# A change to a kernel

A Trainium2 kernel in raw Bass. Each change is traced through the code before it is run; then its result is given, and at the end why.

## The inputs

From the reference program:

~~~python
kernel_name = 'mk_seq_postln_d1_jaxref_r4_702da6'
_drawn_inputs = setup_inputs
def setup_inputs(seed: int=0):
    np.random.seed(seed)
    _w = jnp.asarray
    def _L0_attn_setup():
        import jax, jax.numpy as jnp
        import numpy as np
        B, T, D = (4, 512, 256)
        def ste_sign(x):
            return jax.lax.stop_gradient(jnp.sign(x) - x) + x
        key = jax.random.key(seed)
        kx, kq, kk, kv = jax.random.split(key, 4)
        return {'x': jax.random.normal(kx, (B, T, D), dtype=jnp.float32), 'bv_q': jax.random.normal(kq, (D,), dtype=jnp.float32) * 0.02, 'bv_k': jax.random.normal(kk, (D,), dtype=jnp.float32) * 0.02, 'bv_v': jax.random.normal(kv, (D,), dtype=jnp.float32) * 0.02}
    _L0_attn_in = _L0_attn_setup()
    def _L0_ffn_setup():
        import math
        import jax, jax.numpy as jnp
        import numpy as np
        CAPACITY_FACTOR = 1.25
        key = jax.random.key(seed)
        ks = jax.random.split(key, 5)
        B, S, H, F, E = (4, 1024, 256, 256, 32)
        scale_in = 1.0 / math.sqrt(H)
        scale_mid = 1.0 / math.sqrt(F)
        return {'x': jax.random.normal(ks[0], (B, S, H), dtype=jnp.float32), 'w_router': jax.random.normal(ks[1], (H, E), dtype=jnp.float32) * scale_in, 'w_gate': jax.random.normal(ks[2], (E, H, F), dtype=jnp.float32) * scale_in, 'w_up': jax.random.normal(ks[3], (E, H, F), dtype=jnp.float32) * scale_in, 'w_down': jax.random.normal(ks[4], (E, F, H), dtype=jnp.float32) * scale_mid}
    _L0_ffn_in = _L0_ffn_setup()
    _d = {'L0_attn_x': _L0_attn_in['x'], 'L0_attn_bv_q': _L0_attn_in['bv_q'], 'L0_attn_bv_k': _L0_attn_in['bv_k'], 'L0_attn_bv_v': _L0_attn_in['bv_v'], 'L0_ffn_w_router': _L0_ffn_in['w_router'], 'L0_ffn_w_gate': _L0_ffn_in['w_gate'], 'L0_ffn_w_up': _L0_ffn_in['w_up'], 'L0_ffn_w_down': _L0_ffn_in['w_down']}
    _x0 = _d['L0_attn_x']
    _d['L0_attn_x'] = jax.random.normal(jax.random.fold_in(jax.random.key(seed), 1), (4, 2048, 256), dtype=_x0.dtype)
    del _x0
    return _d
def setup_inputs(seed=0):
    import zlib
    import numpy as np
    out = dict(_drawn_inputs(seed))
    spreads = {}
    factors = {}
    for name, (base, spread) in spreads.items():
        noise = np.random.default_rng([zlib.crc32(name.encode()), seed]).standard_normal(out[name].shape)
        drawn = base * np.exp(spread * noise) if base else spread * noise
        out[name] = jnp.asarray(drawn.astype(out[name].dtype))
    for name, factor in factors.items():
        out[name] = (out[name] * factor).astype(out[name].dtype)
    return out
~~~

## The kernel

This version passes the check below. Parts that the changes do not touch are left out, as marked.

~~~python
from contextlib import ExitStack
import numpy as np
import concourse.bass as bass
from concourse import mybir
ALU = mybir.AluOpType
ACT = mybir.ActivationFunctionType
AX_X = mybir.AxisListType.X
F32 = mybir.dt.float32
F32R = mybir.dt.float32r
BF16 = mybir.dt.bfloat16
U32 = mybir.dt.uint32
P = 128
EPS = 1e-5
MASKED = -30000.0
SKIP = 65536.0
NOBODY = 1 << 20
GT = 4
GQ = GT * P
WRING = 5
SB = 4
PV = SB
SUM = {0: (4, 4), 1: (13, 13), 2: (23, 24), 3: (40, 40)}
STATS = {3: 1, 0: 6, 1: 17, 2: 25}
NORM = {3: (6, 6, 7, 7), 0: (10, 11, 11, 11), 1: (21, 22, 23, 23), 2: (30, 31, 31, 32)}
TURN = {3: 5, 0: 11, 1: 20, 2: 29}
COPY = {3: 9, 0: 14, 1: 23, 2: 33}
ROUTE = {3: 6, 0: 12, 1: 24, 2: 30}
LCOPY = {3: 9, 0: 16, 1: 28, 2: 34}
LTURN = {3: 6, 0: 13, 1: 26, 2: 31}
PICK = {3: 9, 0: 16, 1: 29, 2: 33}
COUNT = {3: 8, 0: 17, 1: 28, 2: 34}
EXPS = {3: 14, 0: 18, 1: 31, 2: 35}
PLACE = {3: 11, 0: 20, 1: 30, 2: 38}
GATE = {3: (14, 15), 0: (18, 19), 1: (30, 30), 2: (37, 39)}
AHEAD = (0, 1)
SIGN = {2: 0, 3: 17, 0: 25, 1: 37}
PREP = {2: 6, 3: 17, 0: 35, 1: 36}
QUERY = {2: 7, 3: 20, 0: 26, 1: 39}
KEY = {1: (1, 3), 2: (8, 10), 3: (24, 24), 0: (31, 33)}
VHIGH = {2: 13, 3: 26, 0: 34, 1: 39}
def kernel_body(nc, x, bv_q, bv_k, bv_v, w_router, w_gate, w_up, w_down, out):
    B, T, D = x.shape
    E, _, F = w_gate.shape
    NT = B * T // P
    NG = T // GQ
    DC, FC = D // P, F // P
    N_TOK = B * T
    CAP = -(-5 * N_TOK // (4 * E))
    ROW = D + 2
    CT = -(-CAP // P)
    CFULL = CAP // P
    CREST = CAP - CFULL * P
    SLOTS = E * CAP
    ZR = 2
    assert NG == 4 and DC == 2 and FC == 2 and NT == 64 and CREST > 0 and E == 32
    STEPS = [(g, j) for g in range(NG) for j in range(GT * g + GT)]
    OFF = [0, 4, 12, 24]
    NS = len(STEPS)
    END = [OFF[g] + GT * g + GT for g in range(NG)]
    U = 4
    assert (E - 4) % U == 0
    out_rows = out.rearrange("b t d -> (b t) d")
    buf = nc.dram_tensor("expert_rows", [SLOTS, ROW], F32)
    buf_rows = buf.ap()
    with ExitStack() as ctx:
        def sb(name, shape, dt):
            return ctx.enter_context(nc.sbuf_tensor(name, shape, dt))
        def sem(name):
            return ctx.enter_context(nc.semaphore(name))
        ps = ctx.enter_context(nc.psum_tensor("ps", [P, 8, 512], F32))
        ident = sb("ident", [P, P], F32)
        identb = sb("identb", [P, P], BF16)
        tri = sb("tri", [P, P], BF16)
        onesb = sb("onesb", [P, P], BF16)
        maskb = sb("maskb", [P, P], BF16)
        iota_d = sb("iota_d", [P, GT, E], F32)
        tok = sb("tok", [P, GT], U32)
        mhalf = sb("mhalf", [P, GT], F32)
        mone = sb("mone", [P, GT], F32)
        eps4 = sb("eps4", [P, 1], F32)
        bvec = sb("bvec", [P, 2, DC], F32)
        bsgn = sb("bsgn", [P, 2, DC], F32)
        bv_row = sb("bv_row", [P, D], F32)
        qk_sgn = sb("qk_sgn", [P, DC], F32)
        w_r = sb("w_r", [P, DC, E], F32)
        spare = sb("spare", [P, 1], F32)
        xall = sb("xall", [P, NT, D], F32)
        v_hl = sb("v_hl", [P, 2, T // P, D], F32R)
        sgn = sb("sgn", [P, DC, GT, P], BF16)
        q_t = sb("q_t", [P, NG, DC, GQ], BF16)
        k_t = sb("k_t", [P, DC, T], BF16)
        a_buf = sb("a_buf", [P, FC * CAP], F32)
        hl_ring = sb("hl_ring", [P, 2, WRING, GQ], F32R)
# ... lines 94 to 110 left out
        UR = 2 * U
        raw = xall[:, 0:6 * UR, :].rearrange("p (s k) f -> p s k f", k=6)
        WK = 5
        w_h, w_l = (v_hl[:, n, 0:WK * 3, :].rearrange("p (s k) f -> p s k f", s=3) for n in range(2))
        r_flat = hl_ring[:, :, :, :].rearrange("p a r t -> p (a r t)")
        XN = DC * 2 * CAP
        x_h, x_l = (r_flat[:, n * 2 * XN:(n + 1) * 2 * XN].rearrange("p (s k t) -> p s k t", s=2, t=2 * CAP)
                    for n in range(2))
        HN = FC * CAP
# ... lines 120 to 125 left out
        RO = CT * ROW
# ... lines 127 to 131 left out
        v_f32 = z[:, :, :, :].rearrange("p a t d -> p (a t) d")[:, 0:GT, :]
        zst = sb("zst", [P, CT, 6], F32)
        zmv = sb("zmv", [P, 3, CT, 2], F32)
        zrs = sb("zrs", [P, 3, 4, CT], F32)
        zq = sb("zq", [P, 5, CT], F32)
        NIDS = 2 * U
        ids = sb("ids", [P, NIDS, CT], U32)
        o_s = (alone[:, 0, 0:CT, :], alone[:, 1, 0:CT, :], o_third[:, :, :])
        x_in = [sem(f"x_in{q}") for q in range(NG)]
        bvec_in = sem("bvec_in")
        bv_row_in = sem("bv_row_in")
        w_r_in = sem("w_r_in")
        zero_step = sem("zero_step")
        zero_out = sem("zero_out")
        consts = sem("consts")
        consts_step = sem("consts_step")
        table_ready = sem("table_ready")
        bsgn_ready = sem("bsgn_ready")
        bv_row_ready = sem("bv_row_ready")
        qksgn_ready = sem("qksgn_ready")
        sgn_ready = sem("sgn_ready")
# ... lines 153 to 158 left out
        sgn_turned = sem("sgn_turned")
        qt_ready = sem("qt_ready")
        qt_in = sem("qt_in")
        kt_ready = sem("kt_ready")
        key_first = sem("key_first")
# ... lines 164 to 224 left out
        def atleast(eng, s, value, settle=False):
            if isinstance(value, int) and value <= 0:
                return
            if settle and not isinstance(value, int):
                value = eng.to_reg(value)
                eng.wait_ge(consts, 11)
            eng.wait_ge(s, value)
        block = ctx.enter_context(nc.Block(no_gpsimd_drain=True))
        M0, M1 = 6, 7
        RN = 8
        logits = ps[:, M0, 0:GT * E].rearrange("p (i e) -> p i e", e=E)
        own_pos, over = (ps[:, M0, (GT + n) * E:(GT + n) * E + GT] for n in range(2))
        def x1_by_act(G, tiles):
            return G * GT + (min(tiles, GT // 2) if isinstance(G, int) and G == B * NG - 1 else tiles)
        def tiles_of(e):
            return range(CFULL + e % 2)
        def tiles_to(e):
            return (2 * CFULL + 1) * (e // 2) + CFULL * (e % 2)
        def stored(e):
            return 16 * sum(len(tiles_of(o)) for o in range(e % 3, e + 1, 3))
        def turned_cols(e):
            return (e % 2) * CAP, (e % 2) * CAP + CAP
        def sums(e, t):
            if e == E - 1 and t == 1:
                return ps[:, 0, 0:D]
            return ps[:, 6 + t // 2, (t % 2) * D:(t % 2 + 1) * D]
        def rest_cols(e):
            return (0, CREST) if e % 2 else (CFULL * P, CAP)
        def own_cols(e):
            return (CREST, CAP) if e % 2 else (0, CFULL * P)
        def cols(k):
            g, j = STEPS[k]
            return g, j, max(0, j - GT * g) * P
        @block.sync
        def _(sp):
            def load_x(b, q):
                src = x[b, q * GQ:(q + 1) * GQ, :].rearrange("(i p) d -> p i d", p=P)
                sp.dma_start(xall[:, bass.ds(b * (T // P) + GT * q, GT), :], src).then_inc(x_in[q], 16)
            load_x(0, 0)
            sp.dma_start(bv_row[:, :], bv_v.partition_broadcast(P)).then_inc(bv_row_in, 16)
            for n, v in enumerate((bv_q, bv_k)):
                sp.dma_start(bvec[:, n, :], v.rearrange("(c p) -> p c", p=P),
                             allow_slow_non_contiguous=True).then_inc(bvec_in, 16)
            load_x(0, 1)
            sp.dma_start(w_r[:, :, :], w_router.rearrange("(c p) e -> p c e", p=P)).then_inc(w_r_in, 16)
            for q in range(2, NG):
                load_x(0, q)
            sp.wait_ge(zero_step, 3)
            zrows = buf_rows.rearrange("(n p r) w -> n p (r w)", p=P, r=ZR)
            for n in range(SLOTS // (P * ZR)):
                sp.dma_start(zrows[n], zero).then_inc(zero_out, 16)
            def store_alone(G, par):
                atleast(sp, alone_ready, G + 1)
                dst = out_rows[bass.ds(G * GQ, GQ), :].rearrange("(i p) d -> p i d", p=P)
                sp.dma_start(dst, alone[:, par, :, :]).then_inc(alone_out[par], 16)
            def turn_signs(b, q):
                sp.wait_ge(sgn_ready, b * NG + q + 1)
                sp.wait_ge(scores_ready, (b - 1) * NS + min(NS, OFF[3] + GT * q + GT))
                sp.dma_start(q_t[:, q, :, :].rearrange("p c (i t) -> p (c i) t", t=P),
                             sgn[:, :, :, :].rearrange("p c i d -> p (c i d)"), transpose=True).then_inc(qt_in, 16)
            def next_x(b, q):
                sp.wait_ge(v_ready, (b - 1) * NG + q + 1)
                sp.wait_ge(sgn_ready, (b - 1) * NG + q + 1)
                load_x(b, q)
            for b in range(1, B):
                G = (b - 1) * NG
# ... lines 291 to 304 left out
            def load_raw(e):
                for n, w in enumerate((w_gate, w_up, w_down)):
                    sp.dma_start(raw[:, e % UR, 2 * n:2 * n + 2, :],
                                 w[e].rearrange("(c p) f -> p c f", p=P)).then_inc(raw_in[e % UR], 16)
            turn_signs(B - 1, 2)
            store_alone((B - 1) * NG - 1, (NG - 1) % 2)
            for e in range(U):
                sp.wait_ge(res_ready, 6 * (e + 1))
                load_raw(e)
            turn_signs(B - 1, 3)
            def load_xs(e):
                rows = buf_rows[e * CAP:e * CAP + CFULL * P, :]
                sp.dma_start(xs[:, e % U, 0:CFULL, :], rows.rearrange("(i p) w -> p i w", p=P))\
                    .then_inc(xs_in[e % U], 16)
            def load_ids(e):
                o = e % NIDS
                sp.dma_start(ids[:, o, 0:CFULL],
                             buf_rows[e * CAP:e * CAP + CFULL * P, D + 1:D + 2].bitcast(U32)
                             .rearrange("(i p) w -> p (i w)", p=P), allow_slow_non_contiguous=True).then_inc(ids_in[o], 16)
                if e % 2:
                    for h in range(2):
                        rows = buf_rows[(e - 1 + h) * CAP + CFULL * P:(e + h) * CAP, D + 1:D + 2].bitcast(U32)
                        sp.dma_start(ids[h * CREST:(h + 1) * CREST, o, CFULL:CT], rows,
                                     allow_slow_non_contiguous=True).then_inc(ids_in[o], 16)
            def load_rest(m):
                for h in range(2):
                    e = 2 * m + h
                    sp.dma_start(xs[h * CREST:(h + 1) * CREST, m % U, CFULL, :],
                                 buf_rows[e * CAP + CFULL * P:(e + 1) * CAP, :]).then_inc(rest_in[m % U], 16)
# ... lines 334 to 369 left out
        def _(pool):
# ... lines 371 to 396 left out
            def values_signed(b, q):
                atleast(pool, x_in[q], (b + 1) * 16, settle=True)
                atleast(pool, v_ready, b * NG + q, settle=True)
                g_.tensor_tensor(v_f32, xall[:, bass.ds(b * (T // P) + GT * q, GT), :],
                                 bv_row[:, :].unsqueeze(1).broadcast_to([P, GT, D]), ALU.mult).then_inc(vs_ready, 1)
            def values_low(b, q):
                sl = slice(GT * q, GT * q + GT)
                atleast(pool, vh_ready, b * NG + q + 1, settle=True)
                g_.tensor_tensor(v_hl[:, 1, sl, :], v_f32, v_hl[:, 0, sl, :].bitcast(F32), ALU.subtract)\
                    .then_inc(v_ready, 1)
# ... lines 407 to 425 left out
            def rows_alone(G, half, par):
                atleast(pool, rstd_step, G * RN + RN, settle=True)
                atleast(pool, x1_ready, x1_by_act(G, GT), settle=True)
                atleast(pool, alone_out[par], half * 16, settle=True)
                g_.tensor_tensor(alone[:, par, :, :], xrow[:, par, :, 0:D],
                                 small[:, 5, :].unsqueeze(2).broadcast_to([P, GT, D]), ALU.mult)\
                    .then_inc(alone_ready, 1)
            def token_numbers(G, par):
                g_.tensor_copy(xrow[:, par, :, D + 1].bitcast(U32), tok[:, :]).then_inc(tok_step, 1)
                atleast(pool, tok_step, G * 2 + 1, settle=True)
                g_.tensor_scalar(tok[:, :], tok[:, :], float(GQ), None, ALU.add).then_inc(tok_step, 1)
                atleast(pool, tok_step, G * 2 + 2, settle=True)
            def scatter(G, par):
                atleast(pool, gate_ready, G + 1, settle=True)
                atleast(pool, slot_ready, G + 1, settle=True)
                for i in range(GT):
                    g_.indirect_dma_start(
                        out=buf_rows, out_offset=bass.IndirectOffsetOnAxis(ap=slot[:, par, i:i + 1], axis=0),
                        in_=xrow[:, par, i, :], in_offset=None, bounds_check=SLOTS - 1,
                        oob_is_err=False).then_inc(scattered[par], 16)
            def batch(b, first, last):
                n = b * NG
                if not first:
                    rstd(n - 1, 1)
                    values_low(b, 1)
                    rows_alone(n - 1, 2 * b - 1, 1)
                    token_numbers(n - 1, 1)
                rstd(n, 0)
                values_signed(b, 2)
                values_low(b, 2)
                rows_alone(n, 2 * b, 0)
                token_numbers(n, 0)
                if not first:
                    scatter(n - 1, 1)
                rstd(n + 1, 1)
                values_signed(b, 3)
                if first:
                    pool.wait_ge(zero_out, 16 * (SLOTS // (P * ZR)))
                rows_alone(n + 1, 2 * b, 1)
                token_numbers(n + 1, 1)
                scatter(n, 0)
                rstd(n + 2, 0)
                values_low(b, 3)
                if not last:
                    values_signed(b + 1, 0)
                rows_alone(n + 2, 2 * b + 1, 0)
                token_numbers(n + 2, 0)
                scatter(n + 1, 1)
                if not last:
                    values_low(b + 1, 0)
                    pool.wait_ge(gate_step, 3 * (n + 2) + 2)
                    values_signed(b + 1, 1)
                if not last:
                    scatter(n + 2, 0)
            pool.wait_ge(consts, 11)
            pool.wait_ge(bv_row_ready, 1)
            pool.wait_ge(x_in[0], 16)
            g_.tensor_tensor(v_f32[:, 0:1, :], xall[:, 0:1, :], bv_row[:, :].unsqueeze(1), ALU.mult)\
                .then_inc(vs_first, 1)
            pool.wait_ge(key_first, 1)
            g_.tensor_tensor(v_f32[:, 1:GT, :], xall[:, 1:GT, :],
                             bv_row[:, :].unsqueeze(1).broadcast_to([P, GT - 1, D]), ALU.mult).then_inc(vs_ready, 1)
            pool.wait_ge(v_first, 1)
            pool.wait_ge(v_ready, 1)
            values_signed(0, 1)
            values_low(0, 1)
            batch(0, True, False)
            for b in range(1, B - 1):
                batch(b, False, False)
            batch(B - 1, False, True)
            last = (B - 1) * NG
            def second_rstd(R, n):
                e, p = R * U + n, n % 2
                ct, q = CFULL + p, e % 3
                pool.wait_ge(zmv_ready, tiles_to(e + 1))
                g_.tensor_scalar(zrs[:, q, 0, 0:ct], zmv[:, q, 0:ct, 1], EPS / 4, None, ALU.add).then_inc(zr_step, 1)
                g_.tensor_tensor(zrs[:, q, 3, 0:ct], zmv[:, q, 0:ct, 0], mone[:, 0:ct], ALU.mult).then_inc(zr_step, 1)
                pool.wait_ge(zr_step, 3 * e + 2)
                g_.tensor_tensor(zrs[:, q, 1, 0:ct], zrs[:, q, 0, 0:ct], mhalf[:, 0:ct], ALU.pow)\
                    .then_inc(zr_step, 1)
                pool.wait_ge(zr_step, 3 * e + 3)
                g_.tensor_tensor(zrs[:, q, 2, 0:ct], zrs[:, q, 3, 0:ct], zrs[:, q, 1, 0:ct], ALU.mult)\
                    .then_inc(zrs_ready, 1)
            def store(R, n, tiles):
                e, p = R * U + n, n % 2
                pool.wait_ge(ids_in[e % NIDS], 16 * (1 + 2 * p) * (e // NIDS + 1))
# ... lines 512 to 529 left out
            def turn(R, n):
                if n >= 3:
                    store(R, n - 3, range(1))
                if n >= 2:
                    second_rstd(R, n - 2)
                if n >= 3:
                    store(R, n - 3, tiles_of(n - 3)[1:])
# ... lines 537 to 544 left out
            RL = (E - 4) // U
            turn(RL, 3)
            store(RL, 1, range(1))
            second_rstd(RL, 2)
            store(RL, 1, tiles_of(1)[1:])
            store(RL, 2, tiles_of(2))
            store(RL, 3, tiles_of(3))
            for o in range(E - 3, E):
                pool.wait_ge(os_out[o % 3], stored(o))
        @block.scalar
        def _(act):
            s_ = nc.scalar
            act.wait_ge(consts, 11)
            s_.activation(spare[:, :], spare[:, :], ACT.Sigmoid).then_inc(table_ready, 1)
            def signs(b, q):
                act.wait_ge(x_in[q], (b + 1) * 16)
                if b > 0:
                    atleast(act, qt_in, 16 * ((b - 1) * NG + q))
                atleast(act, sgn_turned, min(b * NG + q, NG))
                s_.activation(sgn[:, :, :, :].rearrange("p c i d -> p i c d"),
                              xall[:, bass.ds(b * (T // P) + GT * q, GT), :].rearrange("p i (c d) -> p i c d", d=P),
                              ACT.Sign)\
                    .then_inc(sgn_ready, 1)
            def values_high(b, q):
                act.wait_ge(vs_ready, b * NG + q + 1)
                atleast(act, pv_done, (b - 1) * NS + OFF[3] + GT * q + GT)
                s_.activation(v_hl[:, 0, GT * q:GT * q + GT, :], v_f32, ACT.Copy).then_inc(vh_ready, 1)
            def weights(b, k):
                g, j, lo = cols(k)
                n = b * NS + k
                act.wait_ge(scores_ready, n + 1)
                atleast(act, pv_done, n - WRING + 1)
                s_.activation(hl_ring[:, 0, k % WRING, lo:GQ], ps[:, k % SB, lo:GQ], ACT.Sigmoid, scale=0.25)\
                    .then_inc(ah_ready, 1)
                s_.activation(ps[:, k % SB, lo:GQ], ps[:, k % SB, lo:GQ], ACT.Sigmoid, scale=0.25)\
                    .then_inc(a_ready, 1)
            def normalise(G, turn, par, tiles=range(GT)):
                act.wait_ge(rstd_step, G * RN + 4)
                atleast(act, scattered[par], turn * 16 * GT)
                for i in tiles:
                    s_.activation(xrow[:, par, i, 0:D], res[par][:, i, :], ACT.Identity,
                                  bias=small[:, 7, i:i + 1], scale=small[:, 1, i:i + 1]).then_inc(x1_ready, 1)
            def copy_x1t(G, chunks=range(DC)):
                act.wait_ge(x1_turned, G + 1)
                atleast(act, lgt_done, G)
                for c in chunks:
                    s_.activation(x1_t[:, c, :], ps[:, M0 + c, :], ACT.Copy).then_inc(x1t_ready, 1)
            def copy_lgt(G):
                act.wait_ge(lgt_done, G + 1)
                atleast(act, logits_done, G)
                s_.activation(lg_t[:, :], ps[:, M0, 0:P], ACT.Copy).then_inc(lgt_ready, 1)
            def gates(G):
                act.wait_ge(below_ready, G + 1)
                atleast(act, gate_ready, G)
                s_.activation(sg[:, 0, :, :], below[:, :, :], ACT.Sigmoid).then_inc(sg_ready, 1)
                s_.activation(sg[:, 1, :, :], below[:, :, :], ACT.Sigmoid, scale=-1.0).then_inc(sg_ready, 1)
            def high_weights(R, n):
                e, s, p = R * U + n, (R * U + n) % UR, n % 2
                act.wait_ge(raw_in[s], 48 * (e // UR + 1))
                atleast(act, y_done, tiles_to(e - 2) if e > 2 else 0)
                atleast(act, wl_ready, e - 2)
                s_.activation(w_h[:, e % 3, :, :], raw[:, s, 0:WK, :], ACT.Copy).then_inc(wh_ready, 1)
            def batch(b, first, last):
                for k in range(NS):
                    weights(b, k)
                    for g in (3, 0, 1, 2):
                        if g == 3 and first:
                            continue
                        bb = b - 1 if g == 3 else b
                        turn = 2 * b + {3: -1, 0: 0, 1: 0, 2: 1}[g]
                        for i in range(GT):
                            if k == NORM[g][i]:
                                normalise(bb * NG + g, turn, g % 2, range(i, i + 1))
                        if k == COPY[g]:
                            copy_x1t(bb * NG + g)
                        if k == LCOPY[g]:
                            copy_lgt(bb * NG + g)
                        if k == EXPS[g]:
                            gates(bb * NG + g)
                    if first and k == 0:
                        signs(0, 1)
                    if first and k == 5:
                        values_high(0, 1)
                    for q in range(NG):
                        if q in AHEAD and last:
                            continue
                        bb = b + 1 if q in AHEAD else b
                        if k == (max(SIGN[q], 4) if first else SIGN[q]):
                            signs(bb, q)
                        if k == VHIGH[q]:
                            values_high(bb, q)
                    if last and k in (NS - 4, NS - 2):
                        act.wait_ge(pv_done, (B - 1) * NS + OFF[3] + 2 * WK)
                        high_weights(0, (k - NS + 4) // 2)
            signs(0, 0)
            act.wait_ge(bvec_in, 32)
            s_.activation(bsgn[:, :, :], bvec[:, :, :], ACT.Sign).then_inc(bsgn_ready, 1)
            act.wait_ge(bv_row_in, 16)
            s_.activation(bv_row[:, :], bv_row[:, :], ACT.Sign).then_inc(bv_row_ready, 1)
            act.wait_ge(qksgn_ready, 1)
            act.wait_ge(qt_ready, 1)
            s_.activation(k_t[:, 0, 0:GQ], q_t[:, 0, 0, :], ACT.Copy, scale=qk_sgn[:, 0:1]).then_inc(kt_ready, 1)
            act.wait_ge(vs_first, 1)
            s_.activation(v_hl[:, 0, 0:1, :], v_f32[:, 0:1, :], ACT.Copy).then_inc(vh_first, 1)
            batch(0, True, False)
            for b in range(1, B - 1):
                batch(b, False, False)
            batch(B - 1, False, True)
            act.wait_ge(table_ready, 1)
            s_.activation(spare[:, :], spare[:, :], ACT.Exp).then_inc(table_ready, 1)
            normalise(B * NG - 1, 2 * B - 1, 1, range(GT // 2))
            copy_x1t(B * NG - 1, range(1))
            copy_lgt(B * NG - 1)
            act.wait_ge(below_ready, B * NG)
            act.wait_ge(gate_ready, B * NG - 1)
            s_.activation(quot[:, :, :], below[:, :, :], ACT.Exp).then_inc(exp_ready, 1)
            act.wait_ge(table_ready, 2)
            s_.activation(spare[:, :], spare[:, :], ACT.Silu).then_inc(table_ready, 1)
            for par in range(2):
                act.wait_ge(scattered[par], 16 * GT * B * NG // 2)
            act.dma_start(xs[0:CREST, 0, CFULL, :], buf_rows[CFULL * P:CAP, :]).then_inc(rest_in[0], 16)
            def high_x(R, n):
                e, p = R * U + n, n % 2
                act.wait_ge(xs_turned, e + 1)
                lo, hi = turned_cols(e)
                atleast(act, gu_done, FC * (e - 2))
                atleast(act, xl_ready, e - 2)
                if p == 0:
                    s_.activation(x_h[:, e // 2 % 2, :, 0:CFULL * P + P], ps[:, 0:DC, 0:CFULL * P + P], ACT.Copy)\
                        .then_inc(xh_ready, 1)
                else:
                    s_.activation(x_h[:, e // 2 % 2, :, hi - CFULL * P:hi], ps[:, 0:DC, 0:CFULL * P], ACT.Copy)\
                        .then_inc(xh_ready, 1)
            def silu(R, n, f):
                e = R * U + n
                act.wait_ge(gu_done, FC * e + f + 1)
                atleast(act, hp_ready if f == 0 else h_ready, e)
                s_.activation(act_s[:, f, :], ps[:, 2 + 2 * f, 0:CAP], ACT.Silu).then_inc(silu_ready, 1)
            def high_hidden(R, n):
                e, p = R * U + n, n % 2
                lo, hi = own_cols(e)
                act.wait_ge(hp_ready, e + 1)
                atleast(act, y_done, tiles_to(e - 1) if e > 1 else 0)
                s_.activation(act_q[:, e % U, :], ps[:, 3, slice(*rest_cols(e))], ACT.Copy).then_inc(hr_ready, 1)
                s_.activation(act_r[:, p, 0, :], ps[:, 3, lo:hi], ACT.Copy).then_inc(hh_ready, 1)
            def second_norm(R, n):
                e, p = R * U + n, n % 2
                act.wait_ge(zrs_ready, e + 1)
                q = e % 3
                if e >= 3:
                    act.wait_ge(os_out[q], stored(e - 3))
                for t in tiles_of(e)[e == E - 1:]:
                    s_.activation(o_s[q][:, t, :], z[:, q, t, :], ACT.Identity,
                                  bias=zrs[:, q, 2, t:t + 1], scale=zrs[:, q, 1, t:t + 1]).then_inc(os_ready, 1)
            def turn(R, n, ahead=True):
                if ahead and n >= 1:
                    high_weights(R, n + 1)
                silu(R, n, 0)
                if ahead:
                    high_x(R, n + 1)
                high_hidden(R, n)
                if n >= 2:
                    second_norm(R, n - 2)
                silu(R, n, 1)
            act.wait_ge(xs_turned, 1)
            s_.activation(x_h[:, 0, 0, 0:CT * P], ps[:, 0, 0:CT * P], ACT.Copy).then_inc(xh_ready, 1)
            turn(0, 0)
            turn(0, 1)
# ... lines 713 to 717 left out
            RL = (E - 4) // U
            turn(RL, 2)
            turn(RL, 3, ahead=False)
            act.wait_ge(table_ready, 3)
            s_.activation(spare[:, :], spare[:, :], ACT.Sqrt).then_inc(table_ready, 1)
            second_norm(RL, 2)
            act.wait_ge(zmv_ready, tiles_to(E))
            s_.activation(zq[:, 1, :], zmv[:, (E - 1) % 3, :, 1], ACT.Sqrt, bias=eps4[:, 0:1]).then_inc(root_ready, 1)
            second_norm(RL, 3)
        @block.tensor
        def _(pe):
            mm = nc.tensor.matmul
            def keep_warm(n, bank=0, moving=q_t[:, 0, 0, :]):
                for _ in range(n):
                    mm(ps[:, bank, 0:moving.shape[-1]], onesb[:, :], moving, start=True, stop=True)
            def scores(b, k):
                g, j, lo = cols(k)
                n = b * NS + k
                if j == 0:
                    if b == 0:
                        pe.wait_ge(qt_ready, g + 1)
                    else:
                        pe.wait_ge(qt_in, 16 * ((b - 1) * NG + g + 1))
                if j == GT * g:
                    if n == 0:
                        pe.wait_ge(key_first, 1)
                    pe.wait_ge(kt_ready, DC * (b * NG + g + 1) - 1)
                atleast(pe, al_ready, n - SB + 1)
                o = ps[:, k % SB, lo:GQ]
                diag = j >= GT * g
                for c in range(DC):
                    last = mm(o, k_t[:, c, j * P:(j + 1) * P], q_t[:, g, c, lo:GQ],
                              start=(c == 0), stop=(c == DC - 1 and not diag))
                if diag:
                    last = mm(ps[:, k % SB, lo:lo + P], identb[:, :], maskb[:, :], start=False, stop=True)
                last.then_inc(scores_ready, 1)
            def values(b, k):
# ... lines 755 to 772 left out
                last.then_inc(pv_done, 1)
            def turn_signs(b, q):
                n = b * NG + q
                pe.wait_ge(sgn_ready, n + 1)
                o = ps[:, M1, :].bitcast(BF16).rearrange("p (c t) -> p c t", c=DC)
                for c in range(DC):
                    for i in range(GT):
                        last = nc.tensor.transpose(o[:, c, i * P:(i + 1) * P], sgn[:, c, i, :],
                                                   identb[:, :])
                last.then_inc(sgn_turned, 1)
            def turn_x1(G, par):
                for i in range(GT):
                    pe.wait_ge(x1_ready, G * GT + i + 1)
                    for c in range(DC):
                        last = nc.tensor.transpose(ps[:, M0 + c, i * P:(i + 1) * P],
                                                   xrow[:, par, i, c * P:(c + 1) * P], ident[:, :])
                last.then_inc(x1_turned, 1)
            def router(G):
                if G == 0:
                    pe.wait_ge(w_r_in, 16)
                for c in range(DC):
                    if G == B * NG - 1 and c == 1:
                        pe.wait_ge(x1t_late, 1)
                    else:
                        pe.wait_ge(x1t_ready, DC * G + c + 1)
                    for i in range(GT):
                        last = mm(ps[i * E:(i + 1) * E, M0, 0:P], w_r[:, c, :], x1_t[:, c, i * P:(i + 1) * P],
                                  start=(c == 0), stop=(c == DC - 1))
                last.then_inc(lgt_done, 1)
            def turn_logits(G):
                pe.wait_ge(lgt_ready, G + 1)
                nc.tensor.transpose(ps[:, M0, 0:GT * E], lg_t[:, :], ident[:, :]).then_inc(logits_done, 1)
            def counts(G):
                pe.wait_ge(hot_ready, G + 1)
                pe.wait_ge(seen_ready, G + 1)
                rows = hot[:, G % 2, :, :]
                mm(logits, tri[:, :], rows[:, 0:GT, :], start=True, stop=False, skip_group_check=True)
                for h in range(GT - 1):
                    mm(logits[:, h + 1:GT, :], onesb[:, :],
                       rows[:, h, :].unsqueeze(1).broadcast_to([P, GT - 1 - h, E]), start=False, stop=False,
                       skip_group_check=True)
                mm(logits, onesb[:, :], rows[:, GT, :].unsqueeze(1).broadcast_to([P, GT, E]), start=False, stop=True,
                   skip_group_check=True).then_inc(counts_done, 1)
            def batch(b, first, last):
                for k in range(NS):
                    if first and k < 2:
                        values(0, k)
                        if k == 0:
                            turn_signs(0, 1)
                        else:
                            scores(0, SB)
                            scores(0, SB + 1)
                    else:
                        if k + SB < NS:
                            scores(b, k + SB)
                        elif not last:
                            scores(b + 1, k + SB - NS)
                        values(b, k)
                    for g in (3, 0, 1, 2):
                        if g == 3 and first:
                            continue
                        G = (b - 1 if g == 3 else b) * NG + g
                        if k == TURN[g]:
                            prepared = NG if b > 0 else 2 + sum(PREP[q] < k for q in (2, 3))
                            atleast(pe, slot_ready, G)
                            pe.wait_ge(qt_ready, prepared)
                            turn_x1(G, g % 2)
                        if k == ROUTE[g]:
                            router(G)
                        if k == LTURN[g]:
                            turn_logits(G)
                        if k == COUNT[g]:
                            counts(G)
                    for q in range(NG):
                        if first and k == PREP[q] and q not in AHEAD:
                            pe.wait_ge(qt_ready, q)
                            turn_signs(0, q)
            pe.wait_ge(consts, 11)
            keep_warm(28, moving=identb[:, :])
            turn_signs(0, 0)
            keep_warm(12, moving=identb[:, :])
            for k in range(SB):
                scores(0, k)
            keep_warm(5, bank=M0)
            batch(0, True, False)
            for b in range(1, B - 1):
                batch(b, False, False)
            batch(B - 1, False, True)
            G = B * NG - 1
# ... lines 862 to 864 left out
            for c in range(DC):
                for i in (2, 0, 3, 1):
# ... lines 867 to 870 left out
                    turned = nc.tensor.transpose(ps[:, M0 + c, i * P:(i + 1) * P],
                                                 xrow[:, 1, i, c * P:(c + 1) * P], ident[:, :])
                turned.then_inc(x1_turned, 1)
            router(G)
            turn_logits(G)
# ... lines 876 to 947 left out
            def turn(R, n, ahead=True):
                gate_up(R, n, 0)
                if ahead:
                    turn_x(R, n + 1)
                if n >= 1:
                    down(R, n - 1)
                gate_up(R, n, 1)
# ... lines 955 to 962 left out
                for n in range(2, 2 + U):
                    turn(R, n)
            RL = (E - 4) // U
            turn(RL, 2)
            turn(RL, 3, ahead=False)
            down(RL, 3)
        @block.vector
        def _(dve):
            v_ = nc.vector
            dve.wait_ge(bsgn_ready, 1)
            v_.tensor_tensor(qk_sgn[:, :], bsgn[:, 0, :], bsgn[:, 1, :], ALU.mult).then_inc(qksgn_ready, 1)
            v_.memset(hot[:, 0, GT, :], 0.0).then_inc(seen_ready, 1)
            dve.wait_ge(qksgn_ready, 1)
            dve.wait_ge(consts, 11)
            def queries(b, q):
                n = b * NG + q
                dve.wait_ge(sgn_turned, n + 1)
                o = ps[:, M1, :].bitcast(BF16).rearrange("p (c t) -> p c t", c=DC)
                v_.tensor_copy(q_t[:, q, :, :], o).then_inc(qt_ready, 1)
            def keys(b, q, c):
                if b == 0:
                    dve.wait_ge(qt_ready, q + 1)
                else:
                    dve.wait_ge(qt_in, 16 * ((b - 1) * NG + q + 1))
                v_.tensor_scalar(k_t[:, c, q * GQ:(q + 1) * GQ], q_t[:, q, c, :], qk_sgn[:, c:c + 1], None, ALU.mult)\
                    .then_inc(kt_ready, 1)
            def low(b, k):
                g, j, lo = cols(k)
                n = b * NS + k
                r = k % WRING
                dve.wait_ge(ah_ready, n + 1)
                dve.wait_ge(a_ready, n + 1)
                atleast(dve, pv_done, n - WRING + 1)
                v_.tensor_tensor(hl_ring[:, 1, r, lo:GQ], ps[:, k % SB, lo:GQ],
                                 hl_ring[:, 0, r, lo:GQ].bitcast(F32), ALU.subtract).then_inc(al_ready, 1)
            def residual(G, i, done, par):
                dve.wait_ge(pv_done, done)
                atleast(dve, x1_ready, (G - 1) * GT)
                v_.tensor_tensor(res[par][:, i:i + 2, :], ps[:, PV + i // 2, :].rearrange("p (i d) -> p i d", d=D),
                                 xall[:, bass.ds(G * GT + i, 2), :], ALU.add).then_inc(res_ready, 2)
            def row_statistics(G, i, par):
                dve.wait_ge(res_ready, G * GT + i + 2)
                for t in (i, i + 1):
                    v_.bn_stats(stats[:, par, t, :], res[par][:, t, :]).then_inc(stats_step, 1)
            def statistics(G, par):
                row_statistics(G, GT - 2, par)
                dve.wait_ge(stats_step, (G + 1) * GT)
                atleast(dve, rstd_step, G * RN, settle=True)
                for i in range(GT):
                    v_.bn_aggr(mv[:, i, :], stats[:, par, i, :]).then_inc(mv_ready, 1)
            SN = 7
# ... lines 1014 to 1050 left out
            def gate(G, par, part):
                if part == 0:
                    dve.wait_ge(sg_ready, 2 * G + 2)
                    v_.reciprocal(quot[:, :, :], sg[:, 1, :, :]).then_inc(gate_step, 1)
                    dve.wait_ge(gate_step, 3 * G + 1)
                    v_.scalar_tensor_tensor(out=quot[:, :, :], in0=quot[:, :, :], scalar=2.0, in1=sg[:, 0, :, :],
                                            op0=ALU.mult, op1=ALU.mult).then_inc(gate_step, 1)
                    return
                dve.wait_ge(gate_step, 3 * G + 2)
                v_.tensor_reduce(rt[:, 1, :], quot[:, :, :], AX_X, ALU.add).then_inc(gate_step, 1)
                dve.wait_ge(gate_step, 3 * G + 3)
                v_.reciprocal(xrow[:, par, :, D], rt[:, 1, :]).then_inc(gate_ready, 1)
# ... lines 1063 to 1081 left out
            def low_weights(R, n):
                e, s, p = R * U + n, (R * U + n) % UR, n % 2
                dve.wait_ge(wh_ready, e + 1)
                v_.tensor_tensor(w_l[:, e % 3, :, :], raw[:, s, 0:WK, :], w_h[:, e % 3, :, :].bitcast(F32),
                                 ALU.subtract).then_inc(wl_ready, 1)
            def add_pair(b, g, i):
                residual(b * NG + g, i, b * NS + END[g] - GT + i + 2, g % 2)
                if i > 0:
                    row_statistics(b * NG + g, i - 2, g % 2)
            def batch(b, first, last):
                for k in range(NS):
                    low(b, k)
                    if first and k == 0:
                        dve.wait_ge(vh_ready, 1)
                        v_.tensor_tensor(v_hl[:, 1, 1:GT, :], v_f32[:, 1:GT, :], v_hl[:, 0, 1:GT, :].bitcast(F32),
                                         ALU.subtract).then_inc(v_ready, 1)
                    if first and k == 2:
                        queries(0, 1)
                    for g in range(NG):
                        for i in (0, 2):
                            if k == SUM[g][i // 2]:
                                add_pair(b, g, i)
                            if k + NS == SUM[g][i // 2] and not first:
                                add_pair(b - 1, g, i)
                    for g in (3, 0, 1, 2):
                        if g == 3 and first:
                            continue
                        G = (b - 1 if g == 3 else b) * NG + g
                        if k == STATS[g]:
                            statistics(G, g % 2)
                        if k in (PICK[g], PICK[g] + 1):
                            pick(G, k - PICK[g])
                        late = last and g == NG - 2
                        if k == PLACE[g] and not late:
                            place(G, g % 2)
                        for part in range(2):
                            if k == GATE[g][part] and not (late and part == 1):
                                gate(G, g % 2, part)
                    for q in range(NG):
                        if first and k == QUERY[q] and q not in AHEAD:
                            queries(0, q)
                        for c in range(DC):
                            if k == (max(KEY[q][c], 3) if first else KEY[q][c]) and not (q == 0 and last):
                                keys(b + 1 if q == 0 else b, q, c)
            queries(0, 0)
            dve.wait_ge(qt_ready, 1)
            v_.tensor_scalar(k_t[:, 1, 0:GQ], q_t[:, 0, 1, :], qk_sgn[:, 1:2], None, ALU.mult).then_inc(key_first, 1)
            dve.wait_ge(vh_first, 1)
            v_.tensor_tensor(v_hl[:, 1, 0:1, :], v_f32[:, 0:1, :], v_hl[:, 0, 0:1, :].bitcast(F32), ALU.subtract)\
                .then_inc(v_first, 1)
            dve.wait_ge(vs_ready, 1)
            v_.tensor_copy(v_hl[:, 0, 1:GT, :], v_f32[:, 1:GT, :]).then_inc(vh_ready, 1)
            batch(0, True, False)
            for b in range(1, B - 1):
                batch(b, False, False)
            batch(B - 1, False, True)
            G = B * NG - 1
# ... lines 1139 to 1145 left out
            for i in range(GT // 2, GT):
                v_.tensor_scalar(xrow[:, 1, i, 0:D], res[1][:, i, :], mv[:, i, 0:1], small[:, 1, i:i + 1],
                                 ALU.subtract, ALU.mult).then_inc(x1_late, 1)
            gate(G - 1, 0, 1)
            dve.wait_ge(x1_turned, G + 2)
            dve.wait_ge(logits_done, G)
            v_.tensor_copy(x1_t[:, 1, :], ps[:, M0 + 1, :]).then_inc(x1t_late, 1)
            pick(G, 0)
            pick(G, 1)
# ... lines 1155 to 1160 left out
            def low_x(R, n):
                e, p = R * U + n, n % 2
                dve.wait_ge(xh_ready, e + 1)
                atleast(dve, gu_done, FC * (e - 2))
                w = CFULL * P + P if p == 0 else CFULL * P
                lo = 0 if p == 0 else 2 * CAP - w
                v_.tensor_tensor(x_l[:, e // 2 % 2, :, lo:lo + w], ps[:, 0:DC, 0:w],
                                 x_h[:, e // 2 % 2, :, lo:lo + w].bitcast(F32), ALU.subtract).then_inc(xl_ready, 1)
            def hidden(R, n, f):
                e, p = R * U + n, n % 2
                dve.wait_ge(silu_ready, FC * e + f + 1)
                up = ps[:, 3 + 2 * f, 0:CAP]
                if f == 0:
                    v_.tensor_tensor(up, act_s[:, f, :], up, ALU.mult).then_inc(hp_ready, 1)
                else:
                    atleast(dve, y_done, tiles_to(e if p == 0 else e - 1))
                    v_.tensor_tensor(act_h[:, p, :], act_s[:, f, :], up, ALU.mult).then_inc(h_ready, 1)
            def low_hidden(R, n):
                e, p = R * U + n, n % 2
                lo, hi = own_cols(e)
                dve.wait_ge(hh_ready, e + 1)
                v_.tensor_tensor(act_r[:, p, 1, :], ps[:, 3, lo:hi], act_r[:, p, 0, :].bitcast(F32),
                                 ALU.subtract).then_inc(hl_ready, 1)
            def z_statistics(e, t):
                dve.wait_ge(z_step, tiles_to(e) + t + 1)
                v_.bn_stats(zst[:, t, :], z[:, e % 3, t, :]).then_inc(zst_step, 1)
# ... lines 1187 to 1234 left out
            RL = (E - 4) // U
# ... lines 1236 to 1257 left out
_INS = ["L0_attn_x", "L0_attn_bv_q", "L0_attn_bv_k", "L0_attn_bv_v", "L0_ffn_w_router", "L0_ffn_w_gate",
        "L0_ffn_w_up", "L0_ffn_w_down"]
_OUTS = [((4, 2048, 256), "float32")]
def kernel(**inputs):
# ... lines 1262 to 1267 left out
    for name in _INS:
        a = _np.ascontiguousarray(inputs[name])
        arrays[f"in_{name}_dram"] = a
        args.append(nc.dram_tensor(f"in_{name}_dram", a.shape, _mybir.dt.from_np(a.dtype), kind="ExternalInput").ap())
    for i, (shape, dtype) in enumerate(_OUTS):
        dt = _mybir.dt.from_np(_np.dtype(dtype))
        args.append(nc.dram_tensor(f"out_{i}_dram", shape, dt, kind="ExternalOutput").ap())
# ... lines 1275 to 1279 left out
~~~

## The check

Each version is built for the chip and then run in the instruction-level simulator with its race detector on. The run must end, and the outputs must be finite and agree with the reference within bounds. A version can fail by a data race, a semaphore race, a deadlock, NaN or inf, wrong values, a read of memory that it has not written, or a refusal by the build. The simulator fills memory that was never written with NaN and refuses most reads of bytes that still belong to an earlier tile. The race detector takes semaphore waits and drains, with what follows from them, as order. Queue order serves between TensorE's matmuls and transposes, except in the row-tile case below; on another engine it does not order a compute instruction's write after an earlier compute instruction's read, whatever the distance. It also counts as data races, when nothing orders them, two engines on one PSUM bank and 32-partition quadrant, reads included; two matmuls from different row tiles of one tiling mode into one bank and quadrant; and two Pool instructions in which different Q7 cores both read or both write the same 16 partitions, the cores being counted from each operand's start partition. A wait on an engine's compute instruction covers its earlier compute instructions. Most reads of SBUF or PSUM bytes last written under another tensor's name are refused, padding included.

## Change 1, to the kernel above

~~~diff
--- before.py
+++ after.py
@@ -80,7 +80,9 @@
         eps4 = sb("eps4", [P, 1], F32)
         bvec = sb("bvec", [P, 2, DC], F32)
         bsgn = sb("bsgn", [P, 2, DC], F32)
+        bneg = sb("bneg", [P, 2, DC], F32)
         bv_row = sb("bv_row", [P, D], F32)
+        bv_neg = sb("bv_neg", [P, D], F32)
         qk_sgn = sb("qk_sgn", [P, DC], F32)
         w_r = sb("w_r", [P, DC, E], F32)
         spare = sb("spare", [P, 1], F32)
@@ -138,7 +140,11 @@
         ids = sb("ids", [P, NIDS, CT], U32)
         o_s = (alone[:, 0, 0:CT, :], alone[:, 1, 0:CT, :], o_third[:, :, :])
         x_in = [sem(f"x_in{q}") for q in range(NG)]
+        x_half = sem("x_half")
         bvec_in = sem("bvec_in")
+        bias_step = sem("bias_step")
+        sgn_half = sem("sgn_half")
+        q_first = sem("q_first")
         bv_row_in = sem("bv_row_in")
         w_r_in = sem("w_r_in")
         zero_step = sem("zero_step")
@@ -260,11 +266,9 @@
             def load_x(b, q):
                 src = x[b, q * GQ:(q + 1) * GQ, :].rearrange("(i p) d -> p i d", p=P)
                 sp.dma_start(xall[:, bass.ds(b * (T // P) + GT * q, GT), :], src).then_inc(x_in[q], 16)
-            load_x(0, 0)
-            sp.dma_start(bv_row[:, :], bv_v.partition_broadcast(P)).then_inc(bv_row_in, 16)
-            for n, v in enumerate((bv_q, bv_k)):
-                sp.dma_start(bvec[:, n, :], v.rearrange("(c p) -> p c", p=P),
-                             allow_slow_non_contiguous=True).then_inc(bvec_in, 16)
+            for h, landed in enumerate((x_half, x_in[0])):
+                src = x[0, h * GQ // 2:(h + 1) * GQ // 2, :].rearrange("(i p) d -> p i d", p=P)
+                sp.dma_start(xall[:, h * GT // 2:(h + 1) * GT // 2, :], src).then_inc(landed, 16)
             load_x(0, 1)
             sp.dma_start(w_r[:, :, :], w_router.rearrange("(c p) e -> p c e", p=P)).then_inc(w_r_in, 16)
             for q in range(2, NG):
@@ -479,10 +483,11 @@
                     scatter(n + 2, 0)
             pool.wait_ge(consts, 11)
             pool.wait_ge(bv_row_ready, 1)
-            pool.wait_ge(x_in[0], 16)
+            pool.wait_ge(x_half, 16)
             g_.tensor_tensor(v_f32[:, 0:1, :], xall[:, 0:1, :], bv_row[:, :].unsqueeze(1), ALU.mult)\
                 .then_inc(vs_first, 1)
             pool.wait_ge(key_first, 1)
+            pool.wait_ge(x_in[0], 16)
             g_.tensor_tensor(v_f32[:, 1:GT, :], xall[:, 1:GT, :],
                              bv_row[:, :].unsqueeze(1).broadcast_to([P, GT - 1, D]), ALU.mult).then_inc(vs_ready, 1)
             pool.wait_ge(v_first, 1)
@@ -554,6 +559,10 @@
         @block.scalar
         def _(act):
             s_ = nc.scalar
+            for n, v in enumerate((bv_q, bv_k)):
+                act.dma_start(bvec[:, n, :], v.rearrange("(c p) -> p c", p=P),
+                              allow_slow_non_contiguous=True).then_inc(bvec_in, 16)
+            act.dma_start(bv_row[:, :], bv_v.partition_broadcast(P)).then_inc(bv_row_in, 16)
             act.wait_ge(consts, 11)
             s_.activation(spare[:, :], spare[:, :], ACT.Sigmoid).then_inc(table_ready, 1)
             def signs(b, q):
@@ -636,14 +645,15 @@
                     if last and k in (NS - 4, NS - 2):
                         act.wait_ge(pv_done, (B - 1) * NS + OFF[3] + 2 * WK)
                         high_weights(0, (k - NS + 4) // 2)
-            signs(0, 0)
-            act.wait_ge(bvec_in, 32)
-            s_.activation(bsgn[:, :, :], bvec[:, :, :], ACT.Sign).then_inc(bsgn_ready, 1)
-            act.wait_ge(bv_row_in, 16)
-            s_.activation(bv_row[:, :], bv_row[:, :], ACT.Sign).then_inc(bv_row_ready, 1)
+            for tiles, landed, done in ((slice(0, GT // 2), x_half, sgn_half), (slice(GT // 2, GT), x_in[0], sgn_ready)):
+                act.wait_ge(landed, 16)
+                s_.activation(sgn[:, :, tiles, :].rearrange("p c i d -> p i c d"),
+                              xall[:, tiles, :].rearrange("p i (c d) -> p i c d", d=P), ACT.Sign).then_inc(done, 1)
+            turned = ps[:, M1, :].bitcast(BF16).rearrange("p (c t) -> p c t", c=DC)
+            act.wait_ge(sgn_turned, 1)
+            s_.activation(q_t[:, 0, 0, :], turned[:, 0, :], ACT.Copy).then_inc(q_first, 1)
             act.wait_ge(qksgn_ready, 1)
-            act.wait_ge(qt_ready, 1)
-            s_.activation(k_t[:, 0, 0:GQ], q_t[:, 0, 0, :], ACT.Copy, scale=qk_sgn[:, 0:1]).then_inc(kt_ready, 1)
+            s_.activation(k_t[:, 0, 0:GQ], turned[:, 0, :], ACT.Copy, scale=qk_sgn[:, 0:1]).then_inc(kt_ready, 1)
             act.wait_ge(vs_first, 1)
             s_.activation(v_hl[:, 0, 0:1, :], v_f32[:, 0:1, :], ACT.Copy).then_inc(vh_first, 1)
             batch(0, True, False)
@@ -740,6 +750,7 @@
                         pe.wait_ge(qt_in, 16 * ((b - 1) * NG + g + 1))
                 if j == GT * g:
                     if n == 0:
+                        pe.wait_ge(q_first, 1)
                         pe.wait_ge(key_first, 1)
                     pe.wait_ge(kt_ready, DC * (b * NG + g + 1) - 1)
                 atleast(pe, al_ready, n - SB + 1)
@@ -848,8 +859,15 @@
                             pe.wait_ge(qt_ready, q)
                             turn_signs(0, q)
             pe.wait_ge(consts, 11)
-            keep_warm(28, moving=identb[:, :])
-            turn_signs(0, 0)
+            keep_warm(12, moving=identb[:, :])
+            o = ps[:, M1, :].bitcast(BF16).rearrange("p (c t) -> p c t", c=DC)
+            pe.wait_ge(sgn_half, 1)
+            for i in range(GT):
+                if i == GT // 2:
+                    pe.wait_ge(sgn_ready, 1)
+                for c in range(DC):
+                    turned = nc.tensor.transpose(o[:, c, i * P:(i + 1) * P], sgn[:, c, i, :], identb[:, :])
+            turned.then_inc(sgn_turned, 1)
             keep_warm(12, moving=identb[:, :])
             for k in range(SB):
                 scores(0, k)
@@ -969,6 +987,16 @@
         @block.vector
         def _(dve):
             v_ = nc.vector
+            dve.wait_ge(bvec_in, 32)
+            v_.tensor_scalar(bneg[:, :, :], bvec[:, :, :], 0.0, None, ALU.is_lt).then_inc(bias_step, 1)
+            dve.wait_ge(bias_step, 1)
+            v_.scalar_tensor_tensor(out=bsgn[:, :, :], in0=bvec[:, :, :], scalar=0.0, in1=bneg[:, :, :],
+                                    op0=ALU.is_gt, op1=ALU.subtract).then_inc(bsgn_ready, 1)
+            dve.wait_ge(bv_row_in, 16)
+            v_.tensor_scalar(bv_neg[:, :], bv_row[:, :], 0.0, None, ALU.is_lt).then_inc(bias_step, 1)
+            dve.wait_ge(bias_step, 2)
+            v_.scalar_tensor_tensor(out=bv_row[:, :], in0=bv_row[:, :], scalar=0.0, in1=bv_neg[:, :],
+                                    op0=ALU.is_gt, op1=ALU.subtract).then_inc(bv_row_ready, 1)
             dve.wait_ge(bsgn_ready, 1)
             v_.tensor_tensor(qk_sgn[:, :], bsgn[:, 0, :], bsgn[:, 1, :], ALU.mult).then_inc(qksgn_ready, 1)
             v_.memset(hot[:, 0, GT, :], 0.0).then_inc(seen_ready, 1)
@@ -1123,9 +1151,10 @@
                         for c in range(DC):
                             if k == (max(KEY[q][c], 3) if first else KEY[q][c]) and not (q == 0 and last):
                                 keys(b + 1 if q == 0 else b, q, c)
-            queries(0, 0)
-            dve.wait_ge(qt_ready, 1)
-            v_.tensor_scalar(k_t[:, 1, 0:GQ], q_t[:, 0, 1, :], qk_sgn[:, 1:2], None, ALU.mult).then_inc(key_first, 1)
+            turned = ps[:, M1, :].bitcast(BF16).rearrange("p (c t) -> p c t", c=DC)
+            dve.wait_ge(sgn_turned, 1)
+            v_.tensor_copy(q_t[:, 0, 1, :], turned[:, 1, :]).then_inc(qt_ready, 1)
+            v_.tensor_scalar(k_t[:, 1, 0:GQ], turned[:, 1, :], qk_sgn[:, 1:2], None, ALU.mult).then_inc(key_first, 1)
             dve.wait_ge(vh_first, 1)
             v_.tensor_tensor(v_hl[:, 1, 0:1, :], v_f32[:, 0:1, :], v_hl[:, 0, 0:1, :].bitcast(F32), ALU.subtract)\
                 .then_inc(v_first, 1)
~~~

### Trace

1. The hunks in order.
 - Buffers: `bneg` [P,2,2] and `bv_neg` [P,256] F32 are added, about 1 KiB per partition.
 - Semaphores: `x_half`, `bias_step`, `sgn_half`, `q_first` are added.
 - Sync: the first `x` load splits into two two-tile DMAs, on `x_half` and `x_in[0]`. The bias loads leave this queue.
 - Pool: the first product waits on `x_half`, and `x_in[0]` moves before the second.
 - Scalar issues the bias loads. Both Sign activations on the biases go, and `sgn` is written in halves. It copies PSUM bank M1 chunk 0 into `q_t[:, 0, 0, :]` (`q_first`) and builds `k_t[:, 0, 0:GQ]` from the same PSUM chunk.
 - Tensor: scores 0 waits on `q_first`; warm-up goes from 28 to 12; the first eight transposes are written out tile by tile.
 - Vector: bias signs come from compares. `queries(0, 0)` is replaced by a copy and a scale of chunk 1, read from bank M1.

2. Loads of x. Half 0 covers rows 0..255 into tiles 0..1, and half 1 covers rows 256..511 into tiles 2..3. `x_in[0]` still gets exactly 16 for batch 0, so the later waits for `(b + 1) * 16` keep their meaning. Does any reader of tiles 2..3 rely only on `x_half`? Pool's first product reads `xall[:, 0:1, :]`, which is in half 0. Its second reads 1:GT after `pool.wait_ge(x_in[0], 16)`, having already waited on `x_half`. Scalar waits for each half before its half of `sgn`. That closes.

3. Bias loads on Scalar. `bvec_in` gets 2 × 16, and the only wait is `dve.wait_ge(bvec_in, 32)`, the full total. `bv_row_in` gets 16 and Vector waits for it. Scalar may issue plain DMAs (HWDGE), so the queue is legal, and `allow_slow_non_contiguous=True` went with the strided load.

4. Bias signs on Vector. `bneg` is written, then `dve.wait_ge(bias_step, 1)`, then (b > 0) − (b < 0) gives `bsgn`. `bv_neg` is written under `bias_step` 2 and waited for before the combine. The in-place combine writes each `bv_row` element from that same element. The operands are F32 in SBUF, all from partition 0, so none start in different quadrants. A zero bias gives 0, as Sign would. Pool reads `bv_row` after `bv_row_ready`, whose single increment moved to Vector. `qksgn_ready` still follows `bsgn_ready`. Values and order close.

5. Does moving the bias signs create a cycle? Vector needs only the DMAs there, and Scalar issues them before any wait. Scalar later waits for `qksgn_ready`, which Vector reaches without any increment that Scalar makes after that point. Vector then waits for `consts` and `sgn_turned` 1. The Tensor engine needs `sgn_half` and `sgn_ready`, both ahead of Scalar's `sgn_turned` wait. No cycle.

6. First transposes. For i = 0, 1 the wait is `sgn_half`; at i = 2 it is `sgn_ready`. The eighth transpose carries `sgn_turned`, and Tensor matmuls complete in order, so 1 means all eight. The target `o` is bank 7 viewed as BF16: 1024 columns, with chunk c at columns 512c to 512c+511. Chunk 0 fills bytes 0..1023 and chunk 1 fills bytes 1024..2047 of the same 2 KiB bank, over 128 partitions. Each transpose writes 128 aligned adjacent BF16 values, an even run. `sgn_ready` is raised once for quarter 0, so the counts for quarter 1 are unchanged.

7. Readers of bank 7 after `sgn_turned` reaches 1. On Scalar:
 `act.wait_ge(sgn_turned, 1)` then `s_.activation(q_t[:, 0, 0, :], turned[:, 0, :], ACT.Copy)`, and after `qksgn_ready`, the `k_t[:, 0, 0:GQ]` activation from `turned[:, 0, :]`.
 On Vector:
 `dve.wait_ge(sgn_turned, 1)` then `v_.tensor_copy(q_t[:, 0, 1, :], turned[:, 1, :])` and the `k_t[:, 1, 0:GQ]` scale from `turned[:, 1, :]`.
 The destinations are disjoint, and so are the bytes read. Is the bank disjoint? No: by step 6 both chunks lie in bank 7, with all four quadrants on each side. The Trainium skill's PSUM page says that Scalar and Vector accesses to one bank and quadrant collide even at disjoint columns and even when both are reads, with wrong data as a result.

8. Does any semaphore order those two readers? Scalar's first copy is released by `sgn_turned` alone. Vector's copy is released by the same increment, and its scale follows with no wait. `q_first` is waited for only by the Tensor engine in `scores`, and so is the read's other possible witness, `kt_ready`. `key_first` is waited for by Tensor and Pool. Scalar's one later wait, `qksgn_ready`, is an increment made before Vector's `sgn_turned` wait, so it covers none of Vector's bank reads. After its scale Vector waits for `vh_first`, which comes too late. Nothing orders Scalar's copy against Vector's copy in either direction. Both wake from one event, so they would also overlap in practice.

9. Was this pair ordered before? In the old code Vector alone read bank 7 in `queries(0, 0)`, and Scalar read `q_t` in SBUF after `qt_ready`. Removing `act.wait_ge(qt_ready, 1)` and moving the read to PSUM opens the collision.

10. Remaining places. The next writer of bank 7 is `turn_signs(0, 1)` on Tensor, after `scores(0, 0)`, which waits for `q_first`, `key_first` and `kt_ready` ≥ 1. `key_first` and `kt_ready` are on the last reads of the two engines, so all four reads precede the overwrite. `scores` reads both chunks of `q_t` and `k_t` behind the same waits: `q_first` covers `q_t` chunk 0, and `key_first` covers Vector's earlier copy of chunk 1. `signs(0, 1)` waits for `sgn_turned` 1 before overwriting `sgn`. No second fault shows here, nor any build rule broken.

11. Forecast. The one fault is certain on every schedule: Scalar's `q_first` activation and Vector's `tensor_copy` both read PSUM bank 7, over the same quadrants, on one released semaphore with no order between them. The check counts reads on one bank as a data race. It comes in the prologue, before any result could differ. The expected result is a data race by PSUM bank conflict.

Verdict before the run: it fails with a data race (chance of passing: 3 in 100).

### Result

The version failed with a data race.

~~~text
PsumBankConflict: PSUM bank conflict (core 0): DVE READ(ps) and the earlier Activation READ(ps) both use PSUM bank 7, partitions 0-31, and nothing orders them: the earlier instruction is Activation instruction #8 and engine DVE is only synchronized with Activation instructions through #6.
Prior Instruction I-1865 : ACT Activation wait:S[qksgn_ready]>=1 out=[dt.bfloat16@k_t_set:[[4096, 128], [1, 512]]] in=[dt.bfloat16@ps_set+7168:[[8192, 128], [1, 512]], 0, dt.float32@qk_sgn_set:[[2, 128], [1, 1]], 0] func=ActivationFunctionType.Copy  update:S[kt_ready]++1
Current Instruction I-8659 : DVE TensorCopy wait:S[sgn_turned]>=1 out=[dt.bfloat16@q_t_set+512:[[4096, 128], [1, 512]]] in=[dt.bfloat16@ps_set+7680:[[8192, 128], [1, 512]]]  update:S[qt_ready]++1
~~~

## Trying a fix

Steps 7 and 8 found this. The message pairs Activation #8, the `k_t` read at `ps_set+7168`, with Vector's `q_t` copy at `+7680`, both in bank 7. Vector is synchronized through #6 only. Giving chunk 0 bank `M0` separates both reader pairs without a new wait.

~~~diff
--- before.py
+++ after.py
@@ -650,5 +650,5 @@
                 s_.activation(sgn[:, :, tiles, :].rearrange("p c i d -> p i c d"),
                               xall[:, tiles, :].rearrange("p i (c d) -> p i c d", d=P), ACT.Sign).then_inc(done, 1)
-            turned = ps[:, M1, :].bitcast(BF16).rearrange("p (c t) -> p c t", c=DC)
+            turned = ps[:, M0, :].bitcast(BF16).rearrange("p (c t) -> p c t", c=DC)
             act.wait_ge(sgn_turned, 1)
             s_.activation(q_t[:, 0, 0, :], turned[:, 0, :], ACT.Copy).then_inc(q_first, 1)
@@ -861,5 +861,5 @@
             pe.wait_ge(consts, 11)
             keep_warm(12, moving=identb[:, :])
-            o = ps[:, M1, :].bitcast(BF16).rearrange("p (c t) -> p c t", c=DC)
+            o = [ps[:, M0 + c, :].bitcast(BF16).rearrange("p (c t) -> p c t", c=DC) for c in range(DC)]
             pe.wait_ge(sgn_half, 1)
             for i in range(GT):
@@ -867,5 +867,5 @@
                     pe.wait_ge(sgn_ready, 1)
                 for c in range(DC):
-                    turned = nc.tensor.transpose(o[:, c, i * P:(i + 1) * P], sgn[:, c, i, :], identb[:, :])
+                    turned = nc.tensor.transpose(o[c][:, c, i * P:(i + 1) * P], sgn[:, c, i, :], identb[:, :])
             turned.then_inc(sgn_turned, 1)
             keep_warm(12, moving=identb[:, :])
~~~

Scalar then reads chunk 0 only in bank 6 and Vector reads chunk 1 only in bank 7. The next writer of bank 6 is `keep_warm(5, bank=M0)`, after `scores(0, 0)` has waited for `kt_ready` and `key_first`; bank 7's next writer comes later still. Counts and SBUF space stay the same. What remains is a fault elsewhere in the change that stopping here hid, such as a semaphore race in a left-out line. Chance of passing: 88 in 100.

The patched version passed the check.

The run confirms the forecast: no conflict in either bank, and no hidden fault in the left-out lines; the patched version was not run on a chip. The patch cures the fault, since the two engines no longer share a bank there. No wait was added, and the split loads, the split reads and the bias signs all stay. Its cost is that bank 6 is also in use until `scores(0, 0)` has waited; only the first half holds data, but the rule goes by bank and quadrant.

## Why change 1 failed

The rule comes from the Trainium skill's PSUM page and the check alike: two engines on one bank and quadrant collide, reads against reads included, even at disjoint columns. The original kernel was protected because Vector alone read bank 7 there; Scalar read `q_t` after `act.wait_ge(qt_ready, 1)`. By that page a chip whose reads overlapped would raise `PSUM_COLLISION` and mostly return wrong data; this version on a chip was not run.

The trace in hindsight. Steps 7 and 8 decided it, and they hold. Step 8 is loose at "Scalar's one later wait, `qksgn_ready`": `act.wait_ge(vs_first, 1)` follows as well, though after both bank reads, so the finding stands. Its "they would also overlap in practice" is a guess that no run tested. Step 11 names the `q_first` activation as the partner, while the run reported the `k_t` one; both are unordered. The patched version keeps the split loads, the bias signs from compares and the Scalar-queue DMAs, and its pass bears out steps 2 to 6 in the simulator, apart from the bank that step 6 gives chunk 0.

To carry over. When a copy out of PSUM is split between Scalar and Vector, work out the bank and quadrants of each half. If they share a bank and a quadrant, look for waits, direct or through another engine, that order the two accesses; disjoint columns do not separate them, even for reads.
